# Transformer layer: self-attention, masked cross-attention and low-rank experts with layer norms

A Trainium2 kernel in raw Bass, and a series of changes to it. Each change is traced through the code, then its result is given.

The kernel runs self-attention, then cross-attention, then a low-rank expert stage over 8 batches of 128 tokens. Self-attention is software-pipelined: each engine but sync walks steps `(t, j)`, and a batch moves from projection to normalised output over several values of `t`. Cross-attention loops over 16 groups of four tiles, and the expert stage follows in the last group. The operands of the projections are split into a high and a low part, and three of the four products are accumulated in eight PSUM banks that the stages reuse under several names. Hand-overs between engines are ordered by counting semaphores that the code raises and awaits explicitly, and reuses of a bank or buffer by those semaphores and by the order of an engine's own queue.

## The inputs

The reference program's inputs, by name, type and shape:

~~~text
x: float32 [8, 128, 512]
ctx_4096: float32 [8, 128, 512]
mask_BxSxS2_bk0: bool [8, 128, 128]
L0_attn_Wq: float32 [512, 512]
L0_attn_Wk: float32 [128, 512]
L0_attn_Wv: float32 [128, 512]
L0_attn_Wo: float32 [512, 512]
L0_xattn_position_bias: float32 [32, 128, 128]
L0_xattn_ln_weight: float32 [512]
L0_xattn_w_q: float32 [4096, 512]
L0_xattn_w_k: float32 [4096, 512]
L0_xattn_w_v: float32 [4096, 512]
L0_xattn_w_out: float32 [512, 4096]
L0_ffn_W_base: float32 [512, 512]
L0_ffn_b_base: float32 [512]
L0_ffn_lora_A: float32 [16, 8, 512]
L0_ffn_lora_B: float32 [16, 512, 8]
L0_ffn_router_W: float32 [16, 512]
L0_ffn_router_b: float32 [16]
L0_ffn_domain_prior: float32 [16]
L0_ffn_active: int32 [4]
~~~

## The kernel

This version passes the check below. Parts that the changes do not touch are left out, as marked.

~~~python
from contextlib import ExitStack
from dataclasses import dataclass
from typing import Any, Callable
import numpy as np
import concourse.bass as bass
from concourse import mybir
ALU = mybir.AluOpType
ACT = mybir.ActivationFunctionType
AX_X = mybir.AxisListType.X
F32 = mybir.dt.float32
F32R = mybir.dt.float32r
I32 = mybir.dt.int32
U8 = mybir.dt.uint8
P = 128
B, T, D = 8, 128, 512
KC = D // P
H1, G1, DH1 = 32, 8, 16
R1 = H1 // G1
KV1 = G1 * DH1
STK = 4 * DH1
H2, DH2 = 32, 128
HG = 2
NG = H2 // HG
HALF = B // 2
TILES = 2 * HG
E, RK, EA = 16, 8, 4
LN_EPS = 1e-5
PRIOR_EPS = 1e-12
SCALING = 2.0
MASKED = -1.0e30
FLOOR = -1.0e29
PARTS = ((0, 0), (0, 1), (1, 0))
NE = E * RK + E
EXPERT_INPUTS = ("wbase", "war", "wB", "b_base")
def gate(nc, spare):
    nc.vector.memset(spare, 0.0)
class Chain:
    def __init__(self, eng, sem, start):
        self.eng, self.sem, self.start, self.n = eng, sem, start, 0
    def link(self, ins):
        self.n += 1
        ins.then_inc(self.sem, 1)
        self.eng.wait_ge(self.sem, self.start + self.n)
# ... lines 44 to 62 left out
class Memory:
    def __init__(self, nc, whole):
        def left(ctx, name, shape, dt=F32):
            return ctx.enter_context(nc.sbuf_tensor(name, shape, dt, side="left"))
        def right(ctx, name, shape, dt=F32):
            return ctx.enter_context(nc.sbuf_tensor(name, shape, dt, side="right"))
# ... lines 69 to 127 left out
def build(nc, a):
    out_d = a["out"].rearrange("b t d -> (b t) d")
    with ExitStack() as whole:
        def sem(name):
            return whole.enter_context(nc.semaphore(name))
        banks = [whole.enter_context(nc.psum_tensor(f"bank{i}", [P, 512], F32)) for i in range(8)]
# ... lines 134 to 136 left out
def f32(ap):
    return ap.bitcast(F32)
def at_least(eng, sem, value):
    if not isinstance(value, int) or value > 0:
        eng.wait_ge(sem, value)
def live(b):
    return 0 <= b < B
def self_attention(nc, a, sem, banks, mem):
# ... lines 145 to 159 left out
    HB = H1 // 2
# ... lines 161 to 173 left out
    s_rs, s_on, s_onT = sem("a_recip_sums"), sem("a_on"), sem("a_on_transposed")
    s_onhi, s_onlo, s_wout = sem("a_onT_hi"), sem("a_onT_lo"), sem("a_wout")
    s_y, s_bn, s_mv, s_r, s_x1, s_acc = (sem("a_" + n) for n in ("y", "bn", "mean_var", "inverse_roots", "x1", "acc"))
    s_xn, s_xnT, s_xnhi, s_xnlo = sem("a_xn"), sem("a_xn_transposed"), sem("a_xnT_hi"), sem("a_xnT_lo")
    c_pool = sem("a_pool_chain")
    STACKS = (4, 5, 0, 1, 2, 3)
    FIRST_STACK_BANKS = (TA, O0, O1, TA, O1, TA)
    def stack_bank(b, k):
        return FIRST_STACK_BANKS[k] if b == 0 else TA
    def tile(t, j, back):
        n = (t - 2) * G1 + j - back
        return n // G1, n % G1, n
    def sync(sp):
        sp.dma_start(wkv_raw, a["wkv1"]).then_inc(s_kv_in, 16)
# ... lines 188 to 194 left out
        sp.dma_start(causal[:], a["causal"]).then_inc(s_const, 16)
        sp.dma_start(wout_raw, a["wout1"]).then_inc(s_o1_in, 16)
        sp.dma_start(lnw[:], a["lnw"].partition_broadcast(P)).then_inc(s_const, 16)
        for b in range(2, B):
            sp.wait_ge(s_xlo, b)
            sp.dma_start(xT_raw[:], a["xT"][b]).then_inc(s_x, 16)
    def gpsimd(pool):
# ... lines 202 to 207 left out
        def xT_lo(b):
            pool.wait_ge(s_xhi, b + 1)
            at_least(pool, s_q, b - 1)
            nc.gpsimd.tensor_tensor(xT[1][:, b % 2], xT_raw[:], f32(xT[0][:, b % 2]), ALU.subtract).then_inc(s_xlo, 1)
        def inverse_roots(b):
            link = Chain(pool, c_pool, 4 * b)
# ... lines 214 to 216 left out
            link.link(nc.gpsimd.tensor_tensor(cols[:, 1:2], cols[:, 0:1], cols[:, 0:1], ALU.mult))
            nc.gpsimd.tensor_tensor(cols[:, 1:2], cols[:, 1:2], mv[:, 1:2], ALU.mult).then_inc(c_pool, 1)
            assert link.n == 3
            pool.wait_ge(c_pool, 4 * b + 4)
            nc.gpsimd.tensor_tensor(cols[:, 2:3], cols[:, 1:2], eps[:], ALU.add).then_inc(s_r, 1)
            pool.wait_ge(s_r, 2 * b + 1)
            nc.gpsimd.tensor_tensor(cols[:, 3:4], cols[:, 2:3], minus_half[:], ALU.pow).then_inc(s_r, 1)
# ... lines 224 to 227 left out
        def step(t, j):
            if j % 2 == 0 and live(t - 2):
                n = (t - 2) * G1 + j
                pool.wait_ge(s_mx, n + 1)
                nc.gpsimd.tensor_tensor(sm[:, j % 2], sm[:, j % 2],
                                        mx[:, j % 2].rearrange("p (r one) -> p r one", one=1)
                                        .broadcast_to([P, R1, T]), ALU.subtract).then_inc(s_sub, 1)
            if j == 0 and live(t - 4):
                inverse_roots(t - 4)
            if j == (3 if t == 1 else 5) and live(t):
                pool.wait_ge(s_rq, t + 1)
                at_least(pool, s_k3lo, t)
                at_least(pool, s_q3lo, t)
                nc.gpsimd.tensor_tensor(rot[:], rot_a[:], rot_b[:], ALU.add).then_inc(s_rot, 1)
            if j == 7 and live(t):
                pool.wait_ge(s_hi3, t + 1)
                nc.gpsimd.tensor_tensor(q3[:, :, 2 * DH1:3 * DH1],
                                        rot[:, 0:D].rearrange("p (h d) -> p h d", d=DH1),
                                        q3[:, :, 0:DH1], ALU.subtract).then_inc(s_q3lo, 1)
            if j == 3 and live(t - 4):
                b = t - 4
                pool.wait_ge(s_x1, b + 1)
                nc.gpsimd.tensor_tensor(acc[:, b], x1[:], x1[:], ALU.add).then_inc(s_acc, 1)
            if j == 4 and live(t + 1):
                xT_lo(t + 1)
            if j == 3 and t == 2:
                pool.wait_ge(s_o1_in, 16)
                nc.gpsimd.tensor_copy(wout[0][:], wout_raw).then_inc(s_wohi, 1)
            if j == 7 and t == 2:
                pool.wait_ge(s_wo1, KC)
                nc.gpsimd.dma_start(acc[:], a["x"]).then_inc(s_res, 16)
                nc.gpsimd.dma_start(stage[:], a["cT"]).then_inc(s_stage, 16)
        return step
    def scalar(act):
# ... lines 262 to 284 left out
        def step(t, j):
            b, i, n = tile(t, j, 1)
            if live(b):
                at_least(act, s_pt, n - 1)
                if i % 2 == 0:
                    act.wait_ge(s_sub, n // 2 + 1)
                    nc.scalar.activation(pr[:, 0], sm[:, 0], ACT.Exp).then_inc(s_p, 1)
                else:
                    act.wait_ge(s_neg, n // 2 + 1)
                    for r in range(R1):
                        e = nc.scalar.activation(pr[:, 1, r], sm[:, 1, r], ACT.Exp, bias=nmx[:, r:r + 1])
                    e.then_inc(s_p, 1)
            b, i, n = tile(t, j, 2)
            if live(b):
                act.wait_ge(s_pt, n + 1)
                at_least(act, s_pv, n - 1)
                nc.scalar.copy(prT[:, i % 2], pt_bank[i % 2][:].rearrange("p (r t) -> p r t", r=R1))\
                    .then_inc(s_ptc, 1)
            if j == 2 and live(t - 4):
                b = t - 4
                act.wait_ge(s_xnT, b + 1)
                nc.scalar.copy(xnT[0][:, :, b * T:(b + 1) * T],
                               KVB[:].rearrange("p (c t) -> p c t", c=KC)).then_inc(s_xnhi, 1)
            if j == 3 and live(t + 1):
                xT_hi(t + 1)
            if j == 4 and live(t - 3):
                b = t - 3
                act.wait_ge(s_onT, b + 1)
                at_least(act, s_wout, b)
                nc.scalar.copy(onT[0][:], KVB[:].rearrange("p (c t) -> p c t", c=KC)).then_inc(s_onhi, 1)
            if j < 6 and live(t - 1):
                stack_copy(t - 1, STACKS[j], j + 1)
            if j == 6 and live(t):
                act.wait_ge(s_rot, t + 1)
                at_least(act, s_t3, 6 * t)
                nc.scalar.copy(k3[:, :, 0, 0:DH1].bitcast(F32R),
                               rot[:, D:D + KV1].rearrange("p (g d) -> p g d", d=DH1)).then_inc(s_khi, 1)
                nc.scalar.copy(q3[:, :, 0:2 * DH1].bitcast(F32R).rearrange("p h (two d) -> p h two d", two=2),
                               rot[:, 0:D].rearrange("p (h one d) -> p h one d", one=1, d=DH1)
                               .broadcast_to([P, H1, 2, DH1])).then_inc(s_hi3, 1)
        return step
    def vector(dve):
        dve.wait_ge(s_whi, 1)
        nc.vector.tensor_tensor(wkv[1][:], wkv_raw, f32(wkv[0][:]), ALU.subtract).then_inc(s_wkv, 1)
        for i in range(2):
            dve.wait_ge(s_whi, 2 + i)
            nc.vector.tensor_tensor(wq[1][:, 2 * i:2 * i + 2], wq_raw[:, 2 * i:2 * i + 2],
                                    f32(wq[0][:, 2 * i:2 * i + 2]), ALU.subtract).then_inc(s_wq, 1)
        dve.wait_ge(s_rope, 16)
        dve.wait_ge(s_fill, 1)
# ... lines 335 to 344 left out
        def normalise(b, i):
            o = o_bank[i][:, 0:HB * (DH1 + 1)].rearrange("p (h d) -> p h d", d=DH1 + 1)
            hs = slice(i * HB, (i + 1) * HB)
            dve.wait_ge(s_pv, G1 * b + (i + 1) * G1 // 2)
            nc.vector.reciprocal(rs[:, hs], o[:, :, DH1]).then_inc(s_rs, 1)
            dve.wait_ge(s_rs, 2 * b + i + 1)
            nc.vector.tensor_tensor(on[:, hs, :], o[:, :, 0:DH1],
                                    rs[:, hs].rearrange("p (h one) -> p h one", one=1)
                                    .broadcast_to([P, HB, DH1]), ALU.mult).then_inc(s_on, 1)
        def step(t, j):
            if live(t - 2):
# ... lines 356 to 364 left out
                if j % 2 == 1:
                    dve.wait_ge(s_mx, n + 1)
                    nc.vector.tensor_scalar(nmx[:], mx[:, 1], -1.0, None, ALU.mult).then_inc(s_neg, 1)
            if j == 1 and live(t):
                dve.wait_ge(s_kv, t + 1)
                at_least(dve, s_rot, t)
                turn(KVB, D, KV1, 2)
                nc.vector.tensor_copy(v1[:, t % 4, :, 0:DH1],
                                      KVB[:, KV1:2 * KV1].rearrange("p (g d) -> p g d", d=DH1))\
                    .then_inc(s_v1, 1)
            if j == 1 and live(t - 4):
                b = t - 4
                dve.wait_ge(s_r, 2 * (b + 1))
                at_least(dve, s_acc, b)
                nc.vector.tensor_scalar(x1[:], y[:], mv[:, 0:1], cols[:, 0:1], ALU.subtract, ALU.mult)\
                    .then_inc(s_x1, 1)
                dve.wait_ge(s_x1, b + 1)
                nc.vector.scalar_tensor_tensor(out=xn[:], in0=x1[:], scalar=cols[:, 3:4], in1=lnw[:],
                                               op0=ALU.mult, op1=ALU.mult).then_inc(s_xn, 1)
            if j == 3 and live(t - 3):
                normalise(t - 3, 1)
            if j == 3 and live(t - 4):
                b = t - 4
                dve.wait_ge(s_xnhi, b + 1)
                nc.vector.tensor_tensor(xnT[1][:, :, b * T:(b + 1) * T],
                                        KVB[:].rearrange("p (c t) -> p c t", c=KC),
                                        f32(xnT[0][:, :, b * T:(b + 1) * T]), ALU.subtract).then_inc(s_xnlo, 1)
            if j == 4 and live(t):
                dve.wait_ge(s_q, t + 1)
                turn(QB, 0, D, 0).then_inc(s_rq, 1)
            if j == 7 and t == 1:
                dve.wait_ge(s_const, 32)
            if j == 5 and t == 1:
                src = [stack_bank(0, k)[:].rearrange("p (h t) -> p h t", h=4) for k in range(2)]
                for k in range(2):
                    dve.wait_ge(s_t3, k + 1)
                    nc.vector.tensor_copy(k3T[0][STK:P, 4 * k:4 * k + 4, T:2 * T], src[k][STK:P]).then_inc(s_k3Tb, 1)
            if 3 <= j < 3 + KC and t == 2:
                c = j - 3
                dve.wait_ge(s_wohi, 1)
                nc.vector.tensor_tensor(wout[1][:, c], wout_raw[:, c], f32(wout[0][:, c]), ALU.subtract)\
                    .then_inc(s_wo1, 1)
            if j == 5 and live(t - 3):
                b = t - 3
                dve.wait_ge(s_onhi, b + 1)
                nc.vector.tensor_tensor(onT[1][:], KVB[:].rearrange("p (c t) -> p c t", c=KC), f32(onT[0][:]),
                                        ALU.subtract).then_inc(s_onlo, 1)
            if j == 6 and live(t):
                dve.wait_ge(s_khi, t + 1)
                nc.vector.tensor_copy(k3[:, :, 0, 2 * DH1:3 * DH1], k3[:, :, 0, 0:DH1])
                nc.vector.tensor_tensor(k3[:, :, 0, DH1:2 * DH1],
                                        rot[:, D:D + KV1].rearrange("p (g d) -> p g d", d=DH1),
                                        k3[:, :, 0, 0:DH1], ALU.subtract).then_inc(s_k3a, 1)
                dve.wait_ge(s_k3a, t + 1)
                nc.vector.tensor_copy(k3[:, :, 1, 0:3 * DH1], k3[:, :, 0, 0:3 * DH1]).then_inc(s_k3lo, 1)
            if j == 6 and live(t - 2):
                normalise(t - 2, 0)
            if j == 7 and live(t - 3):
                b = t - 3
                dve.wait_ge(s_wout, b + 1)
                at_least(dve, s_res, 16)
                nc.vector.tensor_tensor(y[:], QB[:], acc[:, b], ALU.add).then_inc(s_y, 1)
                dve.wait_ge(s_y, b + 1)
                nc.vector.bn_stats(st[:], y[:]).then_inc(s_bn, 1)
                dve.wait_ge(s_bn, b + 1)
                gate(nc, spare[:, 2:3])
                nc.vector.bn_aggr(mv[:], st[:]).then_inc(s_mv, 1)
        return step
    def tensor(pe, kT_taken):
        def four(bank, blocks):
            for k, blk in enumerate(blocks):
                ins = nc.tensor.transpose(bank[:, k * T:(k + 1) * T], blk, ident[:])
            return ins
        def x_times(b, out, w, lo, n):
            return product(nc, out, [[(xT[p][:, b % 2, c, :], w[q][:, c, lo:lo + n]) for c in range(KC)]
                                     for p, q in PARTS])
        def times(out, p, w, q, cs, first=False, last=False):
            for c in cs:
                ins = nc.tensor.matmul(out, xT[p][:, 0, c, :], w[q][:, c, :], start=first and c == cs[0],
# ... lines 444 to 516 left out
        def step(t, j):
            if live(t - 2):
                scores(t - 2, j)
            b, i, n = tile(t, j, 2)
            if live(b):
                pe.wait_ge(s_p, n + 1)
                at_least(pe, s_ptc, n - 1)
                four(pt_bank[i % 2], [pr[:, i % 2, r] for r in range(R1)]).then_inc(s_pt, 1)
            b, i, n = tile(t, j, 3)
            if live(b):
                pv(b, i, n)
            if j == 0 and t == 0:
                first_kv()
                first_q()
            if j == 0 and t in (1, 2, 4, 5, 6, 7):
                pe.wait_ge(s_xlo, t + 1)
                at_least(pe, s_v1, t)
                at_least(pe, s_onlo, t - 3)
                x_times(t, KVB[:, 0:2 * KV1], wkv, 0, 2 * KV1).then_inc(s_kv, 1)
            if j == 6 and t == 2:
                pe.wait_ge(s_xlo, 4)
                pe.wait_ge(s_v1, 3)
                x_times(3, KVB[:, 0:2 * KV1], wkv, 0, 2 * KV1).then_inc(s_kv, 1)
            if j == (0 if t == 1 else 2) and 0 < t < B:
                at_least(pe, s_y, t - 3)
                at_least(pe, s_rq, t)
                x_times(t, QB[:, 0:D // 2], wq, 0, D // 2)
            if j == (0 if t == 1 else 3) and 0 < t < B:
                x_times(t, QB[:, D // 2:D], wq, D // 2, D // 2).then_inc(s_q, 1)
            if j == 2 and live(t - 4):
                pe.wait_ge(s_xn, t - 3)
                pe.wait_ge(s_v1, min(t + 1, B))
                four(KVB, [xn[:, c * P:(c + 1) * P] for c in range(KC)]).then_inc(s_xnT, 1)
            if j == 4 and live(t - 3):
                pe.wait_ge(s_on, 2 * (t - 2))
                pe.wait_ge(s_v1, min(t + 1, B))
                at_least(pe, s_xnlo, t - 3)
                four(KVB, [on[:, 8 * c:8 * c + 8, :].rearrange("p h d -> p (h d)") for c in range(KC)])\
                    .then_inc(s_onT, 1)
            if j == 0 and t == 1:
                pe.wait_ge(s_ident, 16)
            if j < 6 and t == 1:
                first_stack(j)
            if j < 6 and 0 < t - 1 < B:
                stack(t - 1, STACKS[j])
            if j == 6 and t == 3:
                pe.wait_ge(s_wo1, KC)
            if j == 6 and live(t - 3):
                if t - 3 == B - 2:
                    pe.wait_ge(kT_taken, 1)
                if t - 3 == B - 1:
                    pe.wait_ge(s_y, B - 1)
                pe.wait_ge(s_onlo, t - 2)
                pe.wait_ge(s_rq, min(t + 1, B))
                product(nc, QB[:], [[(onT[p][:, c, :], wout[q][:, c, :]) for c in range(KC)]
                                    for p, q in PARTS]).then_inc(s_wout, 1)
        return step
    return SelfAttention(sync, gpsimd, scalar, vector, tensor, s_stage, s_q, s_q3T, s_s, s_mx, s_ptc, s_on, s_wout, s_y,
                         s_acc, s_xnT, s_xnlo)
def product(nc, out, parts, start=True):
    pairs = [p for part in parts for p in part]
    for i, (lhs, rhs) in enumerate(pairs):
        ins = nc.tensor.matmul(out, lhs, rhs, start=start and i == 0, stop=i == len(pairs) - 1)
    return ins
def layer(nc, a, sem, banks, mem, prev_a, out_d):
    with ExitStack() as ctx:
# ... lines 583 to 593 left out
        S = [SB_, PT1]
        PQ, PK, PT, PO = TA, QB, O1, KVB
        PX = [O0, SA]
        LAST = B + 2
# ... lines 598 to 613 left out
        first_qk1_raw = qk_raw[0][:]
        PIECES = 4
        def piece(ap, k):
            return ap[:, 2 * (k % 2):2 * (k % 2) + 2, k // 2 * HALF * T:(k // 2 + 1) * HALF * T]
        cT_raw = stage[:].rearrange("p (c n) -> p c n", c=KC)
        XT, AR, UT, BASE = [PQ, PK], S, PT, [PO, PX[0], PX[1]]
        e_small, e_act_in, e_half = sem("c_small_in"), sem("c_active_in"), sem("c_minus_half")
        e_pe, e_lp, c_pre = sem("c_prior_eps"), sem("c_log_prior"), sem("c_pre_chain")
        e_wbh, e_wb, e_warh, e_war = sem("c_wb_hi"), sem("c_wb"), sem("c_war_hi"), sem("c_war")
        e_bnx, e_mvx, e_vex, e_rx = sem("c_bn_x"), sem("c_mean_var_x"), sem("c_var_eps_x"), sem("c_rstd_x")
        e_bny, e_mvy, e_vey, e_pwy, e_ry = (sem("c_" + n) for n in ("bn_y", "mean_var_y", "var_eps_y", "rstd_y", "shift_y"))
        e_x2, e_xb, e_xt, e_xh, e_xl = (sem("c_" + n) for n in ("x2", "x2_bias", "x2_transposed", "x2T_hi", "x2T_lo"))
        e_ar, e_lg, e_e, c_soft, e_u, e_ut, e_uc = (sem("c_" + n) for n in (
            "experts_a", "logits", "alpha_exp", "soft_chain", "u", "u_transposed", "uT"))
        e_base, e_y, e_o, e_st = sem("c_sum"), sem("c_y"), sem("c_o"), sem("c_stored")
        SOFT = 6
        s_mask_in, s_experts_in = sem("b_mask_in"), sem("b_experts_in")
        s_chi, s_clo = sem("b_ctx_hi"), sem("b_ctx_lo")
        s_mask = sem("b_mask")
        s_qk_in = [sem(f"b_qk{i}_in") for i in range(HG)]
        s_v_in, s_o_in, s_bias_in = sem("b_v_in"), sem("b_o_in"), sem("b_bias_in")
        s_wqk_h = [sem(f"b_wqk{i}_hi") for i in range(HG)]
# ... lines 636 to 646 left out
        DVE_CHAIN = 3
        block = ctx.enter_context(nc.Block())
        def one(ap, g):
            return ap[bass.ds(g, 1)]
# ... lines 651 to 660 left out
        def _(sp):
            def load_qk(i, g):
                sp.dma_start(qk_raw[i][:], one(a["wqk"], g)[:, :, i].rearrange("g p q c j -> p (g q) c j"))\
                    .then_inc(s_qk_in[i], 16)
            def load_v(g):
                sp.dma_start(v_raw[:], one(a["wv"], g).rearrange("g p c j -> p (g c) j")).then_inc(s_v_in, 16)
            def load_o(g):
                sp.dma_start(o_raw[:], one(a["wo"], g).rearrange("g p i n -> p (g i) n")).then_inc(s_o_in, 16)
            def load_bias(g):
                sp.dma_start(bias[:], one(a["bias"], g).rearrange("g p i k -> p (g i) k")).then_inc(s_bias_in, 16)
# ... lines 671 to 675 left out
            sp.dma_start(active[:], a["active"].partition_broadcast(P)).then_inc(e_act_in, 16)
            sp.wait_ge(s_wqk[0], 1)
            sp.dma_start(first_qk1_raw, one(a["wqk"], 0)[:, :, 1].rearrange("g p q c j -> p (g q) c j"))\
                .then_inc(s_qk_in[1], 16)
            sp.wait_ge(prev_a.s_s, B * G1)
            sp.dma_start(mask8[:], a["mask"]).then_inc(s_mask_in, 16)
            load_bias(0)
            sp.wait_ge(prev_a.s_xnT, B)
            load_o(0)
            sp.wait_ge(s_clo, PIECES)
            at = 0
            for name in EXPERT_INPUTS:
                n = a[name].shape[1]
                sp.dma_start(stage[:, at:at + n], a[name]).then_inc(s_experts_in, 16)
                at += n
            sp.wait_ge(s_wqk[1], 1)
            with sp.Fori(0, NG - 1) as g:
                sp.wait_ge(s_wv, g + 1)
                load_v(g + 1)
                sp.wait_ge(s_wqk[0], g + 1)
                load_qk(0, g + 1)
                sp.wait_ge(s_wqk[1], g + 1)
                load_qk(1, g + 1)
                sp.wait_ge(s_wo, g + 1)
                load_o(g + 1)
                sp.wait_ge(s_bm, TILES * g + TILES)
                load_bias(g + 1)
            for b in range(B):
                sp.wait_ge(e_o, b + 1)
                sp.dma_start(out_d[b * T:(b + 1) * T, :], acc[:, b]).then_inc(e_st, 16)
            sp.wait_ge(e_st, 16 * B)
        @block.gpsimd
        def _(pool):
            def bias_mask(g, s, first):
                n = TILES * g + s
# ... lines 711 to 724 left out
            def add_bias(b):
                pool.wait_ge(e_x2, b + 1)
                nc.gpsimd.tensor_tensor(acc[:, b], x2[:, b % 2], b_base, ALU.add).then_inc(e_xb, 1)
            def rstd_y(b):
                pool.wait_ge(e_mvy, b + 1)
                nc.gpsimd.tensor_tensor(rsty[:, b:b + 1], mvy[:, b, 1:2], eps[:, 0:1], ALU.add).then_inc(e_vey, 1)
                pool.wait_ge(e_vey, b + 1)
                nc.gpsimd.tensor_tensor(rsty[:, b:b + 1], rsty[:, b:b + 1], minus_half[:, 0:1], ALU.pow)\
                    .then_inc(e_pwy, 1)
                pool.wait_ge(e_pwy, b + 1)
                nc.gpsimd.tensor_scalar(nmry[:, b:b + 1], mvy[:, b, 0:1], rsty[:, b:b + 1], -1.0, ALU.mult, ALU.mult)\
                    .then_inc(e_ry, 1)
# ... lines 737 to 792 left out
        def _(act):
# ... lines 794 to 809 left out
            def copy_k(n, m, bank=PK):
                act.wait_ge(s_k, n + 1)
                nc.scalar.copy(kT[:, m % 2], bank[:]).then_inc(s_kT, 1)
# ... lines 813 to 825 left out
            def copy_prT(n, first):
                act.wait_ge(s_t, n + 1)
                if not first:
                    act.wait_ge(s_pv, n)
                nc.scalar.copy(prT[:], PT[:].rearrange("p (b t) -> p b t", b=HALF)).then_inc(s_prT, 1)
# ... lines 831 to 842 left out
            def copy_uT(p):
                act.wait_ge(e_ut, p + 1)
                nc.scalar.copy(uT, UT[:, 0:2 * T]).then_inc(e_uc, 1)
            def last_norm(b):
                act.wait_ge(e_ry, b + 1)
                nc.scalar.activation(acc[:, b], y2[:, b % 2], ACT.Identity, bias=nmry[:, b:b + 1],
                                     scale=rsty[:, b:b + 1]).then_inc(e_o, 1)
            def step(g, first, last):
                for s in range(TILES):
# ... lines 852 to 879 left out
                    if s == 1 and last:
                        act.wait_ge(s_experts_in, 16 * len(EXPERT_INPUTS))
                        act.wait_ge(s_k, TILES * NG - 2)
                        for c in range(KC):
                            nc.scalar.copy(wb[0][:, c], wb_raw[:, c]).then_inc(e_wbh, 1)
                    if s == 3 and last:
                        act.wait_ge(s_k, TILES * NG)
                        act.wait_ge(s_v, B * NG)
                        nc.scalar.copy(war[0], war_raw).then_inc(e_warh, 1)
                    if last and s == TILES - 1:
                        copy_prT(n - 1, False)
                    exps(n, s, first)
                    if not (last and s == TILES - 1):
                        copy_q(n + 1, s + 1)
                        if first and s == TILES - 1:
                            act.wait_ge(e_pe, 1)
                            nc.scalar.activation(logit0[:], prior_eps[:], ACT.Ln).then_inc(e_lp, 1)
                        copy_k(n + 1, s + 1)
                    if not (last and s == TILES - 1):
                        copy_prT(n - 1, False)
                    b = (HALF + 2 * s) % B
                    c = 2 * n + HALF
                    has_v = not (last and s in (1, 3))
                    used = (None if first else TILES * g) if s < 2 else TILES * g + 2
# ... lines 904 to 910 left out
                if last:
# ... lines 912 to 926 left out
                    last_norm(1)
                    exp_alpha(3)
                    copy_uT(2)
                    last_norm(2)
                    last_norm(3)
                    copy_uT(3)
                    for b in range(4, B):
                        last_norm(b)
            def copy_two_v(b):
                act.wait_ge(s_v, b + 2)
                nc.scalar.copy(v[:, b:b + 2, :].rearrange("p b n -> p (b n)"), PQ[:]).then_inc(s_vc, 2)
            step_a = prev_a.scalar(act)
            for t in range(LAST):
# ... lines 940 to 953 left out
        def _(dve):
            def lo(parts, raw, s_h, s_done, count):
                dve.wait_ge(s_h, count)
                nc.vector.tensor_tensor(parts[1][:], raw[:], f32(parts[0][:]), ALU.subtract).then_inc(s_done, 1)
            def masked_scores(n, s, first, link):
                dve.wait_ge(s_s, n + 1)
# ... lines 960 to 967 left out
                link.link(ins)
                nc.vector.tensor_scalar(nmx[:, s % 2], mx[:, s % 2], -1.0, None, ALU.mult).then_inc(s_nm, 1)
            def normalise(n, s, link):
                dve.wait_ge(s_e, n + 1)
                link.link(nc.vector.tensor_scalar(rsum[:, s % 2], sums[:, s % 2], 0.5, None, ALU.max))
                link.link(nc.vector.reciprocal(rsum[:, s % 2], rsum[:, s % 2]))
                nc.vector.tensor_tensor(pr[:, s % 2], pr[:, s % 2],
                                        rsum[:, s % 2].rearrange("p (b one) -> p b one", one=1)
                                        .broadcast_to([P, HALF, T]), ALU.mult).then_inc(s_p, 1)
            def at_lo(n, s):
                dve.wait_ge(s_ah, n + 1)
                nc.vector.tensor_tensor(at[1][:, s // HG, s % HG], PO[:], f32(at[0][:, s // HG, s % HG]),
                                        ALU.subtract).then_inc(s_al, 1)
            def accumulate(n, j, b):
                dve.wait_ge(s_out, 2 * n - HALF + j + 1)
                dve.wait_ge(s_acc, 2 * n - HALF)
                nc.vector.tensor_tensor(acc[:, b], acc[:, b], PX[b % 2][:], ALU.add).then_inc(s_acc, 1)
            def stats_x(b):
                dve.wait_ge(s_acc, B * (NG - 1) + b + 1)
                nc.vector.bn_stats(stx[:, b], acc[:, b]).then_inc(e_bnx, 1)
                dve.wait_ge(e_bnx, b + 1)
                gate(nc, spare[:, 2:3])
                nc.vector.bn_aggr(mvx[:, b], stx[:, b]).then_inc(e_mvx, 1)
            def norm_x(b):
                dve.wait_ge(e_rx, b // 2 + 1)
                if b >= 2:
                    dve.wait_ge(e_xt, b - 1)
                    dve.wait_ge(e_xb, b - 1)
                nc.vector.tensor_scalar(x2[:, b % 2], acc[:, b], mvx[:, b, 0:1], rstx[:, b:b + 1], ALU.subtract,
                                        ALU.mult).then_inc(e_x2, 1)
            def lo_x2(b):
                tok = slice(b * T, (b + 1) * T)
                dve.wait_ge(e_xh, b + 1)
                nc.vector.tensor_tensor(xnT[1][:, :, tok], XT[b % 2][:].rearrange("p (c t) -> p c t", c=KC),
                                        f32(xnT[0][:, :, tok]), ALU.subtract).then_inc(e_xl, 1)
            def wide(ap, n):
                return ap.rearrange("p (one e) -> p one e", one=1).broadcast_to([P, 2, n])
            def tall(ap):
                return ap.rearrange("p (i one) -> p i one", one=1).broadcast_to([P, 2, E])
            def soft(p):
                link = Chain(dve, c_soft, SOFT * p)
                ar = AR[p % 2][:, 0:2 * NE].rearrange("p (i n) -> p i n", i=2)
                dve.wait_ge(e_ar, p + 1)
                link.link(nc.vector.tensor_tensor(logit[:], ar[:, :, E * RK:NE], wide(logit0[:], E), ALU.add))
                link.link(nc.vector.tensor_reduce(nmax[:], logit[:], AX_X, ALU.max))
                nc.vector.tensor_tensor(logit[:], logit[:], tall(nmax[:]), ALU.subtract).then_inc(e_lg, 1)
                dve.wait_ge(e_e, p + 1)
                link.link(nc.vector.tensor_tensor(alpha[:], alpha[:], wide(count[:], E), ALU.mult))
                link.link(nc.vector.reduce_sum(asum[:], alpha[:], AX_X))
                link.link(nc.vector.reciprocal(asum[:], asum[:]))
                link.link(nc.vector.scalar_tensor_tensor(out=alpha[:], in0=alpha[:], scalar=SCALING,
                                                         in1=tall(asum[:]), op0=ALU.mult, op1=ALU.mult))
                assert link.n == SOFT
                if p >= 1:
                    dve.wait_ge(e_ut, p)
                nc.vector.tensor_tensor(u, ar[:, :, 0:E * RK].rearrange("p i (e r) -> p i e r", r=RK),
                                        alpha[:].rearrange("p i (e one) -> p i e one", one=1)
                                        .broadcast_to([P, 2, E, RK]), ALU.mult).then_inc(e_u, 1)
            def sum_y(b):
                dve.wait_ge(e_base, b + 1)
                dve.wait_ge(e_xb, b + 1)
                if b >= 2:
                    dve.wait_ge(e_o, b - 1)
                nc.vector.tensor_tensor(y2[:, b % 2], BASE[b % 3][:], acc[:, b], ALU.add).then_inc(e_y, 1)
                dve.wait_ge(e_y, b + 1)
                nc.vector.bn_stats(sty[:, b], y2[:, b % 2]).then_inc(e_bny, 1)
                dve.wait_ge(e_bny, b + 1)
                gate(nc, spare[:, 3:4])
                nc.vector.bn_aggr(mvy[:, b], sty[:, b]).then_inc(e_mvy, 1)
            def experts_constants():
                pre = Chain(dve, c_pre, 0)
                dve.wait_ge(e_act_in, 16)
                pre.link(nc.vector.tensor_copy(active_f[:], active[:]))
                pre.link(nc.vector.tensor_scalar(count[:], iota[:], active_f[:, 0:1], None, ALU.is_equal))
                for k in range(1, EA):
                    pre.link(nc.vector.tensor_scalar(hit[:], iota[:], active_f[:, k:k + 1], None, ALU.is_equal))
                    pre.link(nc.vector.tensor_tensor(count[:], count[:], hit[:], ALU.add))
                dve.wait_ge(e_lp, 1)
                pre.link(nc.vector.tensor_tensor(logit0[:], logit0[:], router_b[:], ALU.add))
                pre.link(nc.vector.tensor_scalar(hit[:], count[:], 0.0, MASKED, ALU.is_equal, ALU.mult))
                pre.link(nc.vector.tensor_tensor(logit0[:], logit0[:], hit[:], ALU.add))
            def step(g, first, last):
                for s in range(TILES):
                    n = TILES * g + s
# ... lines 1052 to 1063 left out
                    if first and s == 1:
                        step_a(LAST + 1, 3)
                    if s == 2 and not last:
                        lo(wqk[0], qk_raw[0], s_wqk_h[0], s_wqk[0], g + 2)
                    if s == 3 and not last:
                        lo(wqk[1], qk_raw[1], s_wqk_h[1], s_wqk[1], g + 2)
                    normalise(n, s, link)
                    assert link.n == DVE_CHAIN
                    if first and s == 0:
                        step_a(LAST + 1, 1)
                    if s == 1 and last:
                        for c in range(KC):
                            dve.wait_ge(e_wbh, c + 1)
# ... lines 1077 to 1086 left out
                    if first and s == 2:
                        dve.wait_ge(e_small, 48)
                        nc.vector.tensor_scalar(prior_eps[:], prior[:], PRIOR_EPS, None, ALU.add).then_inc(e_pe, 1)
                    if first and s == TILES - 1:
                        experts_constants()
                if last:
                    n = TILES * NG
                    at_lo(n - 1, TILES - 1)
                    norm_x(0)
                    norm_x(1)
                    dve.wait_ge(e_warh, 1)
                    nc.vector.tensor_tensor(war[1], war_raw, f32(war[0]), ALU.subtract).then_inc(e_war, 1)
                    stats_x(2)
                    stats_x(3)
                    lo_x2(0)
                    lo_x2(1)
                    accumulate(n, 0, 4)
                    norm_x(2)
                    norm_x(3)
                    accumulate(n, 1, 5)
                    stats_x(4)
                    stats_x(5)
                    soft(0)
# ... lines 1110 to 1124 left out
                    soft(2)
                    lo_x2(6)
                    lo_x2(7)
                    sum_y(2)
                    sum_y(3)
                    soft(3)
                    for b in range(4, B):
                        sum_y(b)
            def lo_c(k):
                dve.wait_ge(s_chi, k + 1)
                nc.vector.tensor_tensor(piece(cT[1], k), piece(cT_raw, k), f32(piece(cT[0], k)), ALU.subtract)\
                    .then_inc(s_clo, 1)
            def first_lo(parts, raw, s_h, s_done):
                dve.wait_ge(s_h, 1)
                nc.vector.tensor_tensor(parts[1][:], raw, f32(parts[0][:]), ALU.subtract).then_inc(s_done, 1)
            step_a = prev_a.vector(dve)
            for t in range(LAST):
# ... lines 1142 to 1155 left out
            dve.wait_ge(s_mask_in, 16)
            nc.vector.tensor_scalar(mask[:], mask8[:], -1.0, -MASKED, ALU.add, ALU.mult).then_inc(s_mask, 1)
            groups(dve, step)
        @block.tensor
        def _(pe):
            def project_q(g, m):
                i, half = m % HG, m // HG
                tok = slice(half * HALF * T, (half + 1) * HALF * T)
                pe.wait_ge(s_wqk[i], g + 1)
                product(nc, PQ[:], [[(wqk[i][p][:, 0, c], xnT[q][:, c, tok]) for c in range(KC)] for p, q in PARTS])\
                    .then_inc(s_q, 1)
            def project_k(g, m, bank=PK):
                i, half = m % HG, m // HG
                pe.wait_ge(s_wqk[i], g + 1)
                tok = slice(half * HALF * T, (half + 1) * HALF * T)
                product(nc, bank[:], [[(wqk[i][p][:, 1, c], cT[q][:, c, tok]) for c in range(KC)] for p, q in PARTS])\
# ... lines 1172 to 1266 left out
            def experts_a(p):
                if p == 0:
                    pe.wait_ge(e_war, 1)
                if p < 2:
                    pe.wait_ge(s_nm, TILES * NG - 1 + p)
                else:
                    pe.wait_ge(e_u, p - 1)
                for i in range(2):
                    pe.wait_ge(e_xl, 2 * p + i + 1)
                    ins = x2_times(AR[p % 2][:, i * NE:(i + 1) * NE], 2 * p + i, war, True)
                ins.then_inc(e_ar, 1)
            def base(b):
                if b == 0:
                    pe.wait_ge(e_wb, KC)
                    pe.wait_ge(s_al, TILES * NG)
                elif b < 3:
                    pe.wait_ge(s_acc, B * NG - 2 + b)
                else:
                    pe.wait_ge(e_y, b - 2)
                pe.wait_ge(e_xl, b + 1)
                x2_times(BASE[b % 3][:], b, wb, False)
            def transpose_u(p):
                pe.wait_ge(e_u, p + 1)
                if p == 0:
                    pe.wait_ge(s_prT, TILES * NG)
                else:
                    pe.wait_ge(e_uc, p)
                for i in range(2):
                    ins = nc.tensor.transpose(UT[:, i * T:(i + 1) * T], u[:, i].rearrange("p e r -> p (e r)"), ident[:])
                ins.then_inc(e_ut, 1)
            def experts_b(b):
                pe.wait_ge(e_uc, b // 2 + 1)
                nc.tensor.matmul(BASE[b % 3][:], uT[:, (b % 2) * T:(b % 2 + 1) * T], wB, start=False, stop=True)\
                    .then_inc(e_base, 1)
            def step(g, first, last):
                for s in range(TILES):
                    n = TILES * g + s
                    if first and s < 2:
                        first_tiles(s)
                        continue
                    sp = (s - 1) % TILES
# ... lines 1308 to 1326 left out
                    for j in range(2):
                        b = B - 2 + j if moved else (HALF + 2 * s + j) % B
                        pe.wait_ge(s_wv, g + 1 if s < 2 or moved else g + 2)
                        if had_out:
                            pe.wait_ge(s_acc, 2 * n - 5 + j)
                        pe.wait_ge(s_vc, 2 * n + (1 if moved else 3) + j)
                        project_v(b)
                        if j == 0:
                            pv(n - 1, sp, v_ready, False)
                    for j in range(2):
                        pe.wait_ge(s_vc, 2 * n + HALF + j + (-1 if moved else 1))
                        out(j)
                if last:
# ... lines 1340 to 1371 left out
                    base(5)
                    experts_b(4)
                    experts_b(5)
                    transpose_u(3)
                    base(6)
                    experts_b(6)
                    base(7)
                    experts_b(7)
            step_a = prev_a.tensor(pe, s_kT)
            for t in range(LAST):
                for j in range(G1):
                    step_a(t, j)
                    if t < LAST - 1:
                        continue
                    if j == 0:
                        pe.wait_ge(prev_a.s_xnlo, HALF)
                        pe.wait_ge(prev_a.s_q3T, 4 * B)
                        pe.wait_ge(s_wqk[0], 1)
                    if j == 2:
                        pe.wait_ge(prev_a.s_y, B - 2)
# ... lines 1392 to 1423 left out
def kernel(x, ctx_4096, mask_BxSxS2_bk0, L0_attn_Wq, L0_attn_Wk, L0_attn_Wv, L0_attn_Wo, L0_xattn_position_bias,
# ... lines 1425 to 1429 left out
    def arr(v):
        return np.asarray(v)
    def rows(v):
        return np.broadcast_to(v, (P, v.shape[0]))
    def chunks(wt):
        return wt.reshape(KC, P, -1).transpose(1, 0, 2)
    def tokens(v):
        return v.reshape(B, T, KC, P).transpose(0, 3, 2, 1)
    def heads(wm):
        return wm.T.reshape(KC, P, NG, HG, DH2).transpose(2, 1, 0, 3, 4)
# ... lines 1440 to 1470 left out
    for name, v in arrays.items():
        ins[f"in_{name}"] = np.ascontiguousarray(v)
        aps[name] = nc.dram_tensor(f"in_{name}", v.shape, mybir.dt.from_np(v.dtype), kind="ExternalInput").ap()
    aps["out"] = nc.dram_tensor("out_0", (B, T, D), F32, kind="ExternalOutput").ap()
# ... lines 1475 to 1478 left out
~~~

## The check

Each version is built for the chip and then run in the instruction-level simulator with its race detector on. The run must end, and the outputs must be finite and agree with the reference within bounds. A version can fail by a data race (a PSUM bank conflict among them), a semaphore race, a deadlock, NaN or inf, wrong values, a read of memory that it has not written, or a refusal by the build. The simulator fills memory that was never written with NaN and refuses most reads of bytes that still belong to an earlier tile.

## Change 1, to the kernel above

~~~diff
--- before.py
+++ after.py
@@ -177,7 +177,10 @@
     s_xn, s_xnT, s_xnhi, s_xnlo = sem("a_xn"), sem("a_xn_transposed"), sem("a_xnT_hi"), sem("a_xnT_lo")
     c_pool = sem("a_pool_chain")
     STACKS = (4, 5, 0, 1, 2, 3)
+    WOUT_PIECES = {3: (0, 1), 5: (2,), 6: (3,)}
     FIRST_STACK_BANKS = (TA, O0, O1, TA, O1, TA)
+    def late(t):
+        return t in (B, B + 1)
     def stack_bank(b, k):
         return FIRST_STACK_BANKS[k] if b == 0 else TA
     def tile(t, j, back):
@@ -300,7 +303,7 @@
                 at_least(act, s_pv, n - 1)
                 nc.scalar.copy(prT[:, i % 2], pt_bank[i % 2][:].rearrange("p (r t) -> p r t", r=R1))\
                     .then_inc(s_ptc, 1)
-            if j == 2 and live(t - 4):
+            if j == (6 if late(t) else 2) and live(t - 4):
                 b = t - 4
                 act.wait_ge(s_xnT, b + 1)
                 nc.scalar.copy(xnT[0][:, :, b * T:(b + 1) * T],
~~~

The change adds a table `WOUT_PIECES` and a predicate `late`, and moves the scalar engine's copy of `KVB` into `xnT[0]` from `j == 2` to `j == 6` when `t` is `B` or `B + 1`. Two things are to be checked: whether the waits on `s_xnhi`, `s_xnlo` and `s_onT` can all be met in the new order, and whether `KVB` still holds the transposed `xn` at that copy.

At `t = 8` the vector engine, at `j == 3` with `b = 4`, runs `dve.wait_ge(s_xnhi, b + 1)`, a wait for 5, before the subtraction that lifts `s_xnlo` to 5. The fifth increment of `s_xnhi` belongs to the scalar copy for `b = 4`, now at `j == 6`. Ahead of it in the scalar program stands `j == 4`, where `act.wait_ge(s_onT, b + 1)` with `b = 5` asks for 6. That increment comes from the tensor engine's `four(KVB, ...)` of `on` at `j == 4`, which first runs `at_least(pe, s_xnlo, t - 3)`, a wait for 5.

The circle is closed: scalar `j == 4` needs tensor `j == 4`, which needs vector `j == 3`, which needs scalar `j == 6`. The counts stay at `s_onT` 5, `s_xnlo` 4 and `s_xnhi` 4.

`KVB` receives the transposed `xn` of batch 4 from the tensor engine at `j == 2`. The next `four(KVB, ...)` is the one held at `s_xnlo`, so the bank keeps its contents, but the copy that would read them is never reached.

Verdict: it deadlocks.

Result: the version deadlocked.

~~~text
DeadlockException: Deadlock detected!
simulate(): machine quiescent with 31 timeline(s) still parked — deadlock:
  core 0 I-1117: parked on SemWait { wait: SyncWait { sync_type: semaphore, id: 142, ant_name: Some("a_on_transposed"), wait_mode: sem_ge_imm, wait_value: Some(6), wait_reg: None }, receive_overhead_ns: 4 }
  core 0 I-2318: parked on SemWait { wait: SyncWait { sync_type: semaphore, id: 154, ant_name: Some("a_xnT_hi"), wait_mode: sem_ge_imm, wait_value: Some(5), wait_reg: None }, receive_overhead_ns: 7 }
  core 0 I-2320: parked on DeviceAcquire { device: Engine { engine: DVE, component: WAIT_STAGE }, role: OTHER, parts: DeviceParts { mask: 65535, mode: 0 } }
  core 0 I-2322: parked on DeviceAcquire { device: Engine { engine: DVE, component: WAIT_STAGE }, role: OTHER, parts: DeviceParts { mask: 65535, mode: 0 } }
[cut]
~~~

## Change 2, to the kernel above

This one passes the check and is taken as given; a later change starts from it.

~~~diff
--- before.py
+++ after.py
@@ -683,23 +683,28 @@
             sp.wait_ge(prev_a.s_xnT, B)
             load_o(0)
             sp.wait_ge(s_clo, PIECES)
-            at = 0
-            for name in EXPERT_INPUTS:
-                n = a[name].shape[1]
-                sp.dma_start(stage[:, at:at + n], a[name]).then_inc(s_experts_in, 16)
-                at += n
-            sp.wait_ge(s_wqk[1], 1)
-            with sp.Fori(0, NG - 1) as g:
+            def next_group(g, between=None):
                 sp.wait_ge(s_wv, g + 1)
                 load_v(g + 1)
                 sp.wait_ge(s_wqk[0], g + 1)
                 load_qk(0, g + 1)
                 sp.wait_ge(s_wqk[1], g + 1)
                 load_qk(1, g + 1)
+                if between is not None:
+                    between()
                 sp.wait_ge(s_wo, g + 1)
                 load_o(g + 1)
                 sp.wait_ge(s_bm, TILES * g + TILES)
                 load_bias(g + 1)
+            def load_experts():
+                at = 0
+                for name in EXPERT_INPUTS:
+                    n = a[name].shape[1]
+                    sp.dma_start(stage[:, at:at + n], a[name]).then_inc(s_experts_in, 16)
+                    at += n
+            next_group(0, load_experts)
+            with sp.Fori(1, NG - 1) as g:
+                next_group(g)
             for b in range(B):
                 sp.wait_ge(e_o, b + 1)
                 sp.dma_start(out_d[b * T:(b + 1) * T, :], acc[:, b]).then_inc(e_st, 16)
~~~

## Change 3, on top of change 2

This one passes the check and is taken as given; later changes start from it.

~~~diff
--- before.py
+++ after.py
@@ -177,7 +177,10 @@
     s_xn, s_xnT, s_xnhi, s_xnlo = sem("a_xn"), sem("a_xn_transposed"), sem("a_xnT_hi"), sem("a_xnT_lo")
     c_pool = sem("a_pool_chain")
     STACKS = (4, 5, 0, 1, 2, 3)
+    WOUT_PIECES = {3: (0, 1), 5: (2,), 6: (3,)}
     FIRST_STACK_BANKS = (TA, O0, O1, TA, O1, TA)
+    def late(t):
+        return t in (B, B + 1)
     def stack_bank(b, k):
         return FIRST_STACK_BANKS[k] if b == 0 else TA
     def tile(t, j, back):
@@ -300,7 +303,7 @@
                 at_least(act, s_pv, n - 1)
                 nc.scalar.copy(prT[:, i % 2], pt_bank[i % 2][:].rearrange("p (r t) -> p r t", r=R1))\
                     .then_inc(s_ptc, 1)
-            if j == 2 and live(t - 4):
+            if j == (6 if late(t) else 2) and live(t - 4):
                 b = t - 4
                 act.wait_ge(s_xnT, b + 1)
                 nc.scalar.copy(xnT[0][:, :, b * T:(b + 1) * T],
@@ -372,7 +375,7 @@
                 nc.vector.tensor_copy(v1[:, t % 4, :, 0:DH1],
                                       KVB[:, KV1:2 * KV1].rearrange("p (g d) -> p g d", d=DH1))\
                     .then_inc(s_v1, 1)
-            if j == 1 and live(t - 4):
+            if j == (2 if late(t) else 1) and live(t - 4):
                 b = t - 4
                 dve.wait_ge(s_r, 2 * (b + 1))
                 at_least(dve, s_acc, b)
@@ -383,7 +386,7 @@
                                                op0=ALU.mult, op1=ALU.mult).then_inc(s_xn, 1)
             if j == 3 and live(t - 3):
                 normalise(t - 3, 1)
-            if j == 3 and live(t - 4):
+            if j == (7 if late(t) else 3) and live(t - 4):
                 b = t - 4
                 dve.wait_ge(s_xnhi, b + 1)
                 nc.vector.tensor_tensor(xnT[1][:, :, b * T:(b + 1) * T],
@@ -399,11 +402,11 @@
                 for k in range(2):
                     dve.wait_ge(s_t3, k + 1)
                     nc.vector.tensor_copy(k3T[0][STK:P, 4 * k:4 * k + 4, T:2 * T], src[k][STK:P]).then_inc(s_k3Tb, 1)
-            if 3 <= j < 3 + KC and t == 2:
-                c = j - 3
-                dve.wait_ge(s_wohi, 1)
-                nc.vector.tensor_tensor(wout[1][:, c], wout_raw[:, c], f32(wout[0][:, c]), ALU.subtract)\
-                    .then_inc(s_wo1, 1)
+            if t == 2:
+                for c in WOUT_PIECES.get(j, ()):
+                    dve.wait_ge(s_wohi, 1)
+                    nc.vector.tensor_tensor(wout[1][:, c], wout_raw[:, c], f32(wout[0][:, c]), ALU.subtract)\
+                        .then_inc(s_wo1, 1)
             if j == 5 and live(t - 3):
                 b = t - 3
                 dve.wait_ge(s_onhi, b + 1)
@@ -543,14 +546,17 @@
                 x_times(t, QB[:, 0:D // 2], wq, 0, D // 2)
             if j == (0 if t == 1 else 3) and 0 < t < B:
                 x_times(t, QB[:, D // 2:D], wq, D // 2, D // 2).then_inc(s_q, 1)
-            if j == 2 and live(t - 4):
+            if j == (6 if late(t) else 2) and live(t - 4):
                 pe.wait_ge(s_xn, t - 3)
                 pe.wait_ge(s_v1, min(t + 1, B))
+                at_least(pe, s_xnlo, t - 4)
+                if late(t):
+                    pe.wait_ge(s_onlo, t - 2)
                 four(KVB, [xn[:, c * P:(c + 1) * P] for c in range(KC)]).then_inc(s_xnT, 1)
             if j == 4 and live(t - 3):
                 pe.wait_ge(s_on, 2 * (t - 2))
                 pe.wait_ge(s_v1, min(t + 1, B))
-                at_least(pe, s_xnlo, t - 3)
+                at_least(pe, s_xnlo, t - 4 if late(t) else t - 3)
                 four(KVB, [on[:, 8 * c:8 * c + 8, :].rearrange("p h d -> p (h d)") for c in range(KC)])\
                     .then_inc(s_onT, 1)
             if j == 0 and t == 1:
@@ -899,6 +905,7 @@
                         if first and s == TILES - 1:
                             act.wait_ge(e_pe, 1)
                             nc.scalar.activation(logit0[:], prior_eps[:], ACT.Ln).then_inc(e_lp, 1)
+                            nc.scalar.activation(hit[:, 0:1], mem.half1[:], ACT.Exp).then_inc(e_lp, 1)
                         copy_k(n + 1, s + 1)
                     if not (last and s == TILES - 1):
                         copy_prT(n - 1, False)
@@ -1042,12 +1049,12 @@
             def experts_constants():
                 pre = Chain(dve, c_pre, 0)
                 dve.wait_ge(e_act_in, 16)
+                dve.wait_ge(e_lp, 2)
                 pre.link(nc.vector.tensor_copy(active_f[:], active[:]))
                 pre.link(nc.vector.tensor_scalar(count[:], iota[:], active_f[:, 0:1], None, ALU.is_equal))
                 for k in range(1, EA):
                     pre.link(nc.vector.tensor_scalar(hit[:], iota[:], active_f[:, k:k + 1], None, ALU.is_equal))
                     pre.link(nc.vector.tensor_tensor(count[:], count[:], hit[:], ALU.add))
-                dve.wait_ge(e_lp, 1)
                 pre.link(nc.vector.tensor_tensor(logit0[:], logit0[:], router_b[:], ALU.add))
                 pre.link(nc.vector.tensor_scalar(hit[:], count[:], 0.0, MASKED, ALU.is_equal, ALU.mult))
                 pre.link(nc.vector.tensor_tensor(logit0[:], logit0[:], hit[:], ALU.add))
@@ -1072,6 +1079,9 @@
                         lo(wqk[0], qk_raw[0], s_wqk_h[0], s_wqk[0], g + 2)
                     if s == 3 and not last:
                         lo(wqk[1], qk_raw[1], s_wqk_h[1], s_wqk[1], g + 2)
+                    if s == 3 and last:
+                        dve.wait_ge(e_warh, 1)
+                        nc.vector.tensor_tensor(war[1], war_raw, f32(war[0]), ALU.subtract).then_inc(e_war, 1)
                     normalise(n, s, link)
                     assert link.n == DVE_CHAIN
                     if first and s == 0:
@@ -1099,12 +1109,10 @@
                     at_lo(n - 1, TILES - 1)
                     norm_x(0)
                     norm_x(1)
-                    dve.wait_ge(e_warh, 1)
-                    nc.vector.tensor_tensor(war[1], war_raw, f32(war[0]), ALU.subtract).then_inc(e_war, 1)
                     stats_x(2)
-                    stats_x(3)
                     lo_x2(0)
                     lo_x2(1)
+                    stats_x(3)
                     accumulate(n, 0, 4)
                     norm_x(2)
                     norm_x(3)
~~~

## Change 4, on top of change 3

~~~diff
--- before.py
+++ after.py
@@ -623,6 +623,8 @@
             return ap[:, 2 * (k % 2):2 * (k % 2) + 2, k // 2 * HALF * T:(k // 2 + 1) * HALF * T]
         cT_raw = stage[:].rearrange("p (c n) -> p c n", c=KC)
         XT, AR, UT, BASE = [PQ, PK], S, PT, [PO, PX[0], PX[1]]
+        HALVES = [slice(0, D // 2), slice(D // 2, D)]
+        LAST_BASE = [BASE[(B - 1) % 3][:, 0:D // 2], XT[0][:, 0:D // 2]]
         e_small, e_act_in, e_half = sem("c_small_in"), sem("c_active_in"), sem("c_minus_half")
         e_pe, e_lp, c_pre = sem("c_prior_eps"), sem("c_log_prior"), sem("c_pre_chain")
         e_wbh, e_wb, e_warh, e_war = sem("c_wb_hi"), sem("c_wb"), sem("c_war_hi"), sem("c_war")
@@ -632,6 +634,7 @@
         e_ar, e_lg, e_e, c_soft, e_u, e_ut, e_uc = (sem("c_" + n) for n in (
             "experts_a", "logits", "alpha_exp", "soft_chain", "u", "u_transposed", "uT"))
         e_base, e_y, e_o, e_st = sem("c_sum"), sem("c_y"), sem("c_o"), sem("c_stored")
+        e_last = sem("c_last_o")
         SOFT = 6
         s_mask_in, s_experts_in = sem("b_mask_in"), sem("b_experts_in")
         s_chi, s_clo = sem("b_ctx_hi"), sem("b_ctx_lo")
@@ -712,7 +715,10 @@
             with sp.Fori(1, NG - 1) as g:
                 next_group(g)
             for b in range(B):
-                sp.wait_ge(e_o, b + 1)
+                if b < B - 1:
+                    sp.wait_ge(e_o, b + 1)
+                else:
+                    sp.wait_ge(e_last, 1)
                 sp.dma_start(out_d[b * T:(b + 1) * T, :], acc[:, b]).then_inc(e_st, 16)
             sp.wait_ge(e_st, 16 * B)
         @block.gpsimd
@@ -942,7 +948,7 @@
                     last_norm(2)
                     last_norm(3)
                     copy_uT(3)
-                    for b in range(4, B):
+                    for b in range(4, B - 1):
                         last_norm(b)
             def copy_two_v(b):
                 act.wait_ge(s_v, b + 2)
@@ -1079,9 +1085,6 @@
                         lo(wqk[0], qk_raw[0], s_wqk_h[0], s_wqk[0], g + 2)
                     if s == 3 and not last:
                         lo(wqk[1], qk_raw[1], s_wqk_h[1], s_wqk[1], g + 2)
-                    if s == 3 and last:
-                        dve.wait_ge(e_warh, 1)
-                        nc.vector.tensor_tensor(war[1], war_raw, f32(war[0]), ALU.subtract).then_inc(e_war, 1)
                     normalise(n, s, link)
                     assert link.n == DVE_CHAIN
                     if first and s == 0:
@@ -1109,10 +1112,12 @@
                     at_lo(n - 1, TILES - 1)
                     norm_x(0)
                     norm_x(1)
+                    dve.wait_ge(e_warh, 1)
+                    nc.vector.tensor_tensor(war[1], war_raw, f32(war[0]), ALU.subtract).then_inc(e_war, 1)
                     stats_x(2)
+                    stats_x(3)
                     lo_x2(0)
                     lo_x2(1)
-                    stats_x(3)
                     accumulate(n, 0, 4)
                     norm_x(2)
                     norm_x(3)
@@ -1141,8 +1146,25 @@
                     sum_y(2)
                     sum_y(3)
                     soft(3)
-                    for b in range(4, B):
+                    for b in range(4, B - 1):
                         sum_y(b)
+                    last_sum()
+            def last_sum():
+                b = B - 1
+                dve.wait_ge(e_xb, B)
+                dve.wait_ge(e_o, b - 1)
+                for h in range(2):
+                    dve.wait_ge(e_base, b + 1 + h)
+                    nc.vector.tensor_tensor(y2[:, b % 2, HALVES[h]], LAST_BASE[h], acc[:, b, HALVES[h]], ALU.add)\
+                        .then_inc(e_y, 1)
+                    dve.wait_ge(e_y, b + 1 + h)
+                    nc.vector.bn_stats(stx[:, h], y2[:, b % 2, HALVES[h]]).then_inc(e_bny, 1)
+                dve.wait_ge(e_bny, b + 2)
+                gate(nc, spare[:, 3:4])
+                nc.vector.bn_aggr(mvy[:, b], stx[:, 0:2].rearrange("p h s -> p (h s)")).then_inc(e_mvy, 1)
+                dve.wait_ge(e_pwy, B)
+                nc.vector.tensor_scalar(acc[:, b], y2[:, b % 2], mvy[:, b, 0:1], rsty[:, b:b + 1], ALU.subtract,
+                                        ALU.mult).then_inc(e_last, 1)
             def lo_c(k):
                 dve.wait_ge(s_chi, k + 1)
                 nc.vector.tensor_tensor(piece(cT[1], k), piece(cT_raw, k), f32(piece(cT[0], k)), ALU.subtract)\
@@ -1311,6 +1333,16 @@
                 pe.wait_ge(e_uc, b // 2 + 1)
                 nc.tensor.matmul(BASE[b % 3][:], uT[:, (b % 2) * T:(b % 2 + 1) * T], wB, start=False, stop=True)\
                     .then_inc(e_base, 1)
+            def last_base(h):
+                if h == 0:
+                    pe.wait_ge(e_y, B - 3)
+                    pe.wait_ge(e_xl, B)
+                    pe.wait_ge(e_uc, B // 2)
+                pairs = [(xnT[p][:, c, (B - 1) * T:B * T], wb[q][:, c, HALVES[h]]) for p, q in PARTS for c in range(KC)]
+                for i, (lhs, rhs) in enumerate(pairs):
+                    nc.tensor.matmul(LAST_BASE[h], lhs, rhs, start=i == 0, stop=False)
+                nc.tensor.matmul(LAST_BASE[h], uT[:, ((B - 1) % 2) * T:((B - 1) % 2 + 1) * T], wB[:, HALVES[h]],
+                                 start=False, stop=True).then_inc(e_base, 1)
             def step(g, first, last):
                 for s in range(TILES):
                     n = TILES * g + s
@@ -1388,8 +1420,8 @@
                     transpose_u(3)
                     base(6)
                     experts_b(6)
-                    base(7)
-                    experts_b(7)
+                    for h in range(2):
+                        last_base(h)
             step_a = prev_a.tensor(pe, s_kT)
             for t in range(LAST):
                 for j in range(G1):
~~~

The change splits the last batch's sum into two column halves in separate banks, normalises it on the vector engine, and moves the `war[1]` subtraction back after the last group's tile loop. Two things are to be checked: whether `XT[0]` has been fully read before `last_base` writes it, and whether `mvy` and `rsty` are final for batch `B - 1` when `last_sum` writes `acc`.

`lo_x2(b)` reads `XT[b % 2]`, so `XT[0]` has its last vector reader at `b = 6`, and each call adds 1 to `e_xl`. `last_base(0)` runs `pe.wait_ge(e_xl, B)`, and a count of 8 needs all eight calls. `lo_x2(6)` had itself awaited `e_xh` at 7, which stands for the high part in `xnT[0]`. The second half, which writes `XT[0]`, follows these waits on the same queue. The first half goes to `BASE[1]`, last read by `sum_y(4)`, and `pe.wait_ge(e_y, B - 3)` asks for that fifth sum.

`bn_aggr` writes `mvy[:, 7]` after `e_bny` reaches 9, seven full sums and two halves, and lifts `e_mvy` to 8. `rstd_y(7)` awaits 8, adds `eps`, awaits `e_vey` at 8, takes the power and lifts `e_pwy` to 8. `dve.wait_ge(e_pwy, B)` stands before the `tensor_scalar`; the later `nmry` line only reads both operands. The store awaits `e_last`, raised by that `tensor_scalar`.

The moved `war[1]` subtraction still waits for `e_warh`, and `experts_a(0)` still waits for `e_war`.

Verdict: it passes the check.

Result: the version passed the check.

## Change 5, on top of change 3

~~~diff
--- before.py
+++ after.py
@@ -623,6 +623,8 @@
             return ap[:, 2 * (k % 2):2 * (k % 2) + 2, k // 2 * HALF * T:(k // 2 + 1) * HALF * T]
         cT_raw = stage[:].rearrange("p (c n) -> p c n", c=KC)
         XT, AR, UT, BASE = [PQ, PK], S, PT, [PO, PX[0], PX[1]]
+        HALVES = [slice(0, D // 2), slice(D // 2, D)]
+        LAST_BASE = [BASE[(B - 1) % 3][:, 0:D // 2], XT[0][:, 0:D // 2]]
         e_small, e_act_in, e_half = sem("c_small_in"), sem("c_active_in"), sem("c_minus_half")
         e_pe, e_lp, c_pre = sem("c_prior_eps"), sem("c_log_prior"), sem("c_pre_chain")
         e_wbh, e_wb, e_warh, e_war = sem("c_wb_hi"), sem("c_wb"), sem("c_war_hi"), sem("c_war")
@@ -632,6 +634,7 @@
         e_ar, e_lg, e_e, c_soft, e_u, e_ut, e_uc = (sem("c_" + n) for n in (
             "experts_a", "logits", "alpha_exp", "soft_chain", "u", "u_transposed", "uT"))
         e_base, e_y, e_o, e_st = sem("c_sum"), sem("c_y"), sem("c_o"), sem("c_stored")
+        e_last = sem("c_last_o")
         SOFT = 6
         s_mask_in, s_experts_in = sem("b_mask_in"), sem("b_experts_in")
         s_chi, s_clo = sem("b_ctx_hi"), sem("b_ctx_lo")
@@ -712,7 +715,10 @@
             with sp.Fori(1, NG - 1) as g:
                 next_group(g)
             for b in range(B):
-                sp.wait_ge(e_o, b + 1)
+                if b < B - 1:
+                    sp.wait_ge(e_o, b + 1)
+                else:
+                    sp.wait_ge(e_last, 1)
                 sp.dma_start(out_d[b * T:(b + 1) * T, :], acc[:, b]).then_inc(e_st, 16)
             sp.wait_ge(e_st, 16 * B)
         @block.gpsimd
@@ -942,7 +948,7 @@
                     last_norm(2)
                     last_norm(3)
                     copy_uT(3)
-                    for b in range(4, B):
+                    for b in range(4, B - 1):
                         last_norm(b)
             def copy_two_v(b):
                 act.wait_ge(s_v, b + 2)
@@ -1141,8 +1147,25 @@
                     sum_y(2)
                     sum_y(3)
                     soft(3)
-                    for b in range(4, B):
+                    for b in range(4, B - 1):
                         sum_y(b)
+                    last_sum()
+            def last_sum():
+                b = B - 1
+                dve.wait_ge(e_xb, B)
+                dve.wait_ge(e_o, b - 1)
+                for h in range(2):
+                    dve.wait_ge(e_base, b + 1 + h)
+                    nc.vector.tensor_tensor(y2[:, b % 2, HALVES[h]], LAST_BASE[h], acc[:, b, HALVES[h]], ALU.add)\
+                        .then_inc(e_y, 1)
+                    dve.wait_ge(e_y, b + 1 + h)
+                    nc.vector.bn_stats(stx[:, h], y2[:, b % 2, HALVES[h]]).then_inc(e_bny, 1)
+                dve.wait_ge(e_bny, b + 2)
+                gate(nc, spare[:, 3:4])
+                nc.vector.bn_aggr(mvy[:, b], stx[:, 0:2].rearrange("p h s -> p (h s)")).then_inc(e_mvy, 1)
+                dve.wait_ge(e_pwy, B)
+                nc.vector.tensor_scalar(acc[:, b], y2[:, b % 2], mvy[:, b, 0:1], rsty[:, b:b + 1], ALU.subtract,
+                                        ALU.mult).then_inc(e_last, 1)
             def lo_c(k):
                 dve.wait_ge(s_chi, k + 1)
                 nc.vector.tensor_tensor(piece(cT[1], k), piece(cT_raw, k), f32(piece(cT[0], k)), ALU.subtract)\
@@ -1311,6 +1334,16 @@
                 pe.wait_ge(e_uc, b // 2 + 1)
                 nc.tensor.matmul(BASE[b % 3][:], uT[:, (b % 2) * T:(b % 2 + 1) * T], wB, start=False, stop=True)\
                     .then_inc(e_base, 1)
+            def last_base(h):
+                if h == 0:
+                    pe.wait_ge(e_y, B - 3)
+                    pe.wait_ge(e_xl, B)
+                    pe.wait_ge(e_uc, B // 2)
+                pairs = [(xnT[p][:, c, (B - 1) * T:B * T], wb[q][:, c, HALVES[h]]) for p, q in PARTS for c in range(KC)]
+                for i, (lhs, rhs) in enumerate(pairs):
+                    nc.tensor.matmul(LAST_BASE[h], lhs, rhs, start=i == 0, stop=False)
+                nc.tensor.matmul(LAST_BASE[h], uT[:, ((B - 1) % 2) * T:((B - 1) % 2 + 1) * T], wB[:, HALVES[h]],
+                                 start=False, stop=True).then_inc(e_base, 1)
             def step(g, first, last):
                 for s in range(TILES):
                     n = TILES * g + s
@@ -1388,8 +1421,8 @@
                     transpose_u(3)
                     base(6)
                     experts_b(6)
-                    base(7)
-                    experts_b(7)
+                    for h in range(2):
+                        last_base(h)
             step_a = prev_a.tensor(pe, s_kT)
             for t in range(LAST):
                 for j in range(G1):
~~~

The change computes the last batch's sum as two column halves in separate banks, normalises it on the vector engine, and gates its store on `e_last`. Two things are to be checked: whether the counts of `e_base`, `e_y`, `e_bny` and `e_o` reach the values that `last_sum` awaits, and whether the half of `XT[0]` that `last_base` writes is no longer needed by `lo_x2`.

`experts_b` adds 1 to `e_base` for each of batches 0 to 6, which makes 7, and `last_base` adds 1 per half, giving 8 and 9. `last_sum` waits for `b + 1 + h`, 8 and then 9. `sum_y` leaves `e_y` and `e_bny` at 7; the halves lift both to 9, against waits of 8 and 9 on `e_y` and 9 on `e_bny`. `last_norm` covers batches 0 to 6, so `e_o` ends at 7. `last_sum` asks for 6, which `last_norm(5)`, the previous reader of `y2[:, 1]`, supplies. The sync engine asks `e_o` for 1 to 7 and then `e_last` for 1.

`lo_x2(b)` reads `XT[b % 2]`, so `XT[0]` is last read at `b = 6`. `pe.wait_ge(e_xl, B)` in `last_base(0)` needs all eight increments, one per `lo_x2`, and `last_base(1)` follows on the same queue.

The halves lie in `BASE[1]`, which is `O0`, and `XT[0]`, which is `TA`. The Trainium skill's page "PSUM — Partial Sum Buffer" reports that two engines on different banks run clean, so half 0 may be read while half 1 is written.

Verdict: it passes the check.

Result: the version passed the check.
